# Token attention: PSUM placement for the first value projection, order of the sync engine's row-maximum transfers, timing of the ones rows, and position of the output copies in the ScalarE stream

A Trainium2 kernel in raw Bass, reviewed for correctness before it was run.

## The reference

~~~python
import numpy as np
import jax
import jax.numpy as jnp
def _softmax(x, axis=-1):
    return jax.nn.softmax(x, axis=axis)
def _gelu(x):
    return jax.nn.gelu(x, approximate=True)
def _silu(x):
    return jax.nn.silu(x)
def _sigmoid(x):
    return jax.nn.sigmoid(x)
def _layernorm(x, axis=-1, eps=1e-05):
    m = jnp.mean(x, axis=axis, keepdims=True)
    v = jnp.var(x, axis=axis, keepdims=True)
    return (x - m) / jnp.sqrt(v + eps)
def _scatter_add(tgt, idx, src, axis=0):
    return tgt.at[idx].add(src)
def _segment_sum(src, seg, n):
    return jax.ops.segment_sum(src, seg, n)
kernel_name = 'mk_audio_tower_d1_tok_audfeat512_r4_8bbcc0'
def setup_inputs(seed: int=0):
    np.random.seed(seed)
    _w = jnp.asarray
    def _rec_inputs():
        import jax
        import jax.numpy as jnp
        _rk = jax.random.key(seed)
        x = -0.000292821 + 1.00034 * jax.random.normal(jax.random.fold_in(_rk, 1), (8, 750, 128), jnp.float32)
        return x
    x = _rec_inputs()
    def _L0_tok_setup():
        import jax, jax.numpy as jnp
        import numpy as np
        from jax import lax
        N_HEAD = 8
        def _conv1d_valid(x, w):
            return lax.conv_general_dilated(x, w, window_strides=(1,), padding='VALID', dimension_numbers=('NWC', 'WIO', 'NWC'))
        def _proj(x, w, b, n_head):
            y = jax.nn.elu(_conv1d_valid(x, w) + b)
            B, L, D = y.shape
            y = y.reshape(B, L, n_head, D // n_head)
            return y.transpose(0, 2, 1, 3)
        key = jax.random.key(seed)
        ks = jax.random.split(key, 7)
        d_in, d_out, kern = (128, 128, 3)
        s = 0.05
        return {'x': jax.random.normal(ks[0], (4, 512, d_in), jnp.float32), 'WQ': jax.random.normal(ks[1], (kern, d_in, d_out), jnp.float32) * s, 'WK': jax.random.normal(ks[2], (kern, d_in, d_out), jnp.float32) * s, 'WV': jax.random.normal(ks[3], (kern, d_in, d_out), jnp.float32) * s, 'BQ': jax.random.normal(ks[4], (d_out,), jnp.float32) * s, 'BK': jax.random.normal(ks[5], (d_out,), jnp.float32) * s, 'BV': jax.random.normal(ks[6], (d_out,), jnp.float32) * s}
    _L0_tok_all = _L0_tok_setup()
    _L0_tok_in = {k: v for k, v in _L0_tok_all.items() if k in ('WQ', 'WK', 'WV', 'BQ', 'BK', 'BV')}
    del _L0_tok_all
    def _L0_attn_setup():
        import jax, jax.numpy as jnp
        import numpy as np
        DIM = 128
        QK_DIM = DIM // 8
        EXPAND_DIM = DIM * 2
        LN_EPS = 1e-05
        def _layer_norm(x):
            mu = jnp.mean(x, axis=-1, keepdims=True)
            var = jnp.mean(jnp.square(x - mu), axis=-1, keepdims=True)
            return (x - mu) * jax.lax.rsqrt(var + LN_EPS)
        key = jax.random.key(seed)
        k1, k2, k3 = jax.random.split(key, 3)
        B, N = (8, 512)
        x = jax.random.normal(k1, (B, N, DIM), dtype=jnp.float32)
        out_e = 2 * QK_DIM + 2 * EXPAND_DIM
        be = float(np.sqrt(6.0 / (DIM + out_e)))
        expand = jax.random.uniform(k2, (DIM, out_e), minval=-be, maxval=be, dtype=jnp.float32)
        bp = float(np.sqrt(6.0 / (EXPAND_DIM + DIM)))
        project = jax.random.uniform(k3, (EXPAND_DIM, DIM), minval=-bp, maxval=bp, dtype=jnp.float32)
        position_bias_mult = jnp.array(4.0, dtype=jnp.float32)
        return {'x': x, 'expand': expand, 'project': project, 'position_bias_mult': position_bias_mult}
    _L0_attn_all = _L0_attn_setup()
    _L0_attn_in = {k: v for k, v in _L0_attn_all.items() if k in ('expand', 'project', 'position_bias_mult')}
    del _L0_attn_all
    def _L0_ffn_setup():
        import jax, jax.numpy as jnp
        import numpy as np
        E = 64
        K = 2
        CAP = 128
        H = 128
        FFN = 512
        B, S = (8, 1024)
        key = jax.random.key(seed)
        ks = jax.random.split(key, 6)
        hidden_states = jax.random.normal(ks[0], (B, S, H), dtype=jnp.float32)
        router_w = jax.random.normal(ks[1], (E, H), dtype=jnp.float32) * (0.01 / np.sqrt(H))
        w1 = jax.random.normal(ks[2], (FFN, H), dtype=jnp.float32) * (1.0 / np.sqrt(H))
        b1 = jnp.zeros((FFN,), dtype=jnp.float32)
        w2 = jax.random.normal(ks[3], (H, FFN), dtype=jnp.float32) * (1.0 / np.sqrt(FFN))
        b2 = jnp.zeros((H,), dtype=jnp.float32)
        return {'hidden_states': hidden_states, 'router_w': router_w, 'w1': w1, 'b1': b1, 'w2': w2, 'b2': b2}
    _L0_ffn_all = _L0_ffn_setup()
    _L0_ffn_in = {k: v for k, v in _L0_ffn_all.items() if k in ('router_w', 'w1', 'b1', 'w2', 'b2')}
    del _L0_ffn_all
    return {'x': x, 'L0_tok_WQ': _L0_tok_in['WQ'], 'L0_tok_WK': _L0_tok_in['WK'], 'L0_tok_WV': _L0_tok_in['WV'], 'L0_tok_BQ': _L0_tok_in['BQ'], 'L0_tok_BK': _L0_tok_in['BK'], 'L0_tok_BV': _L0_tok_in['BV'], 'L0_attn_expand': _L0_attn_in['expand'], 'L0_attn_project': _L0_attn_in['project'], 'L0_attn_position_bias_mult': _L0_attn_in['position_bias_mult'], 'L0_ffn_router_w': _L0_ffn_in['router_w'], 'L0_ffn_w1': _L0_ffn_in['w1'], 'L0_ffn_b1': _L0_ffn_in['b1'], 'L0_ffn_w2': _L0_ffn_in['w2'], 'L0_ffn_b2': _L0_ffn_in['b2']}
def reference(x, L0_tok_WQ, L0_tok_WK, L0_tok_WV, L0_tok_BQ, L0_tok_BK, L0_tok_BV, L0_attn_expand, L0_attn_project, L0_attn_position_bias_mult, L0_ffn_router_w, L0_ffn_w1, L0_ffn_b1, L0_ffn_w2, L0_ffn_b2):
    import jax
    import jax.numpy as jnp
    def _L0_tok_ref(x, WQ, WK, WV, BQ, BK, BV):
        import jax, jax.numpy as jnp
        import numpy as np
        from jax import lax
        N_HEAD = 8
        def _conv1d_valid(x, w):
            return lax.conv_general_dilated(x, w, window_strides=(1,), padding='VALID', dimension_numbers=('NWC', 'WIO', 'NWC'))
        def _proj(x, w, b, n_head):
            y = jax.nn.elu(_conv1d_valid(x, w) + b)
            B, L, D = y.shape
            y = y.reshape(B, L, n_head, D // n_head)
            return y.transpose(0, 2, 1, 3)
        q = _proj(x, WQ, BQ, N_HEAD)
        k = _proj(x, WK, BK, N_HEAD)
        v = _proj(x, WV, BV, N_HEAD)
        dh = q.shape[-1]
        scores = jnp.einsum('bhqd,bhkd->bhqk', q, k) / jnp.sqrt(jnp.float32(dh))
        attn = jax.nn.softmax(scores, axis=-1)
        out = jnp.einsum('bhqk,bhkd->bhqd', attn, v)
        B, H, L, D = out.shape
        return out.transpose(0, 2, 1, 3).reshape(B, L, H * D)
    def _L0_attn_ref(x, expand, project, position_bias_mult):
        import jax, jax.numpy as jnp
        import numpy as np
        DIM = 128
        QK_DIM = DIM // 8
        EXPAND_DIM = DIM * 2
        LN_EPS = 1e-05
        def _layer_norm(x):
            mu = jnp.mean(x, axis=-1, keepdims=True)
            var = jnp.mean(jnp.square(x - mu), axis=-1, keepdims=True)
            return (x - mu) * jax.lax.rsqrt(var + LN_EPS)
        B, N, _ = x.shape
        nx = _layer_norm(x)
        h = nx @ expand
        q = h[..., :QK_DIM]
        k = h[..., QK_DIM:2 * QK_DIM]
        linear = h[..., 2 * QK_DIM:2 * QK_DIM + EXPAND_DIM]
        pre_gelu = h[..., 2 * QK_DIM + EXPAND_DIM:]
        gated = linear * jax.nn.gelu(pre_gelu, approximate=False)
        local = gated[..., :EXPAND_DIM - DIM]
        v = gated[..., EXPAND_DIM - DIM:]
        pos = jnp.arange(N)
        rel = (pos[None, :] - pos[:, None]).astype(x.dtype)
        causal = pos[None, :] <= pos[:, None]
        mask = jnp.where(causal, jax.nn.sigmoid(rel + position_bias_mult), -jnp.inf)
        logits = jnp.einsum('bqd,bkd->bqk', q, k) / jnp.sqrt(jnp.array(QK_DIM, dtype=x.dtype)) + mask
        scores = jax.nn.softmax(logits, axis=-1)
        attn = jnp.einsum('bqk,bkd->bqd', scores, v)
        return x + jnp.concatenate([local, attn], axis=-1) @ project
    def _L0_ffn_ref(hidden_states, router_w, w1, b1, w2, b2):
        import jax, jax.numpy as jnp
        import numpy as np
        E = 64
        K = 2
        CAP = 128
        H = 128
        FFN = 512
        B, S = (8, 1024)
        orig_shape = hidden_states.shape
        x = hidden_states.reshape(-1, orig_shape[-1])
        T = x.shape[0]
        N = T * K
        logits = jnp.einsum('th,eh->te', x, router_w)
        probs_full = jax.nn.softmax(logits, axis=-1)
        probs, idx = jax.lax.top_k(probs_full, K)
        flat_e = idx.reshape(-1)
        flat_p = probs.reshape(-1)
        order = jnp.argsort(flat_e, stable=True)
        sorted_e = flat_e[order]
        counts = jnp.zeros((E,), jnp.int32).at[flat_e].add(1)
        offsets = jnp.concatenate([jnp.zeros((1,), jnp.int32), jnp.cumsum(counts)[:-1]])
        pos = jnp.arange(N, dtype=jnp.int32) - offsets[sorted_e]
        keep = pos < CAP
        slot = sorted_e * CAP + jnp.minimum(pos, CAP - 1)
        dest = jnp.where(keep, slot, E * CAP)
        tok = order // K
        buf = jnp.zeros((E * CAP + 1, x.shape[-1]), x.dtype).at[dest].set(x[tok])
        buf = buf[:-1]
        h = jax.nn.gelu(jnp.einsum('nh,fh->nf', buf, w1) + b1, approximate=False)
        y = jnp.einsum('nf,hf->nh', h, w2) + b2
        gate = jnp.where(keep, flat_p[order], 0.0)
        contrib = y[jnp.minimum(slot, E * CAP - 1)] * gate[:, None]
        out = jnp.zeros_like(x).at[tok].add(contrib)
        return out.reshape(orig_shape)
    h = _L0_tok_ref(x, L0_tok_WQ, L0_tok_WK, L0_tok_WV, L0_tok_BQ, L0_tok_BK, L0_tok_BV)
    h = h + _L0_attn_ref(_layernorm(h, axis=-1), L0_attn_expand, L0_attn_project, L0_attn_position_bias_mult)
    h = h + _L0_ffn_ref(_layernorm(h, axis=-1), L0_ffn_router_w, L0_ffn_w1, L0_ffn_b1, L0_ffn_w2, L0_ffn_b2)
    return h
_drawn_inputs = setup_inputs
def setup_inputs(seed=0):
    import zlib
    import numpy as np
    out = dict(_drawn_inputs(seed))
    spreads = {'L0_ffn_b1': (0.0, 0.8), 'L0_ffn_b2': (0.0, 0.8)}
    factors = {'L0_tok_BK': 5.729, 'L0_ffn_router_w': 8.0, 'L0_ffn_w1': 7.506, 'L0_ffn_w2': 6.851}
    for name, (base, spread) in spreads.items():
        noise = np.random.default_rng([zlib.crc32(name.encode()), seed]).standard_normal(out[name].shape)
        drawn = base * np.exp(spread * noise) if base else spread * noise
        out[name] = jnp.asarray(drawn.astype(out[name].dtype))
    for name, factor in factors.items():
        out[name] = (out[name] * factor).astype(out[name].dtype)
    return out
~~~

## The kernel before

This version passed the check below.

Parts that the change does not touch are left out, as marked.

~~~python
from contextlib import ExitStack
import concourse.bass as bass
from concourse import mybir
F32 = mybir.dt.float32
BF16 = mybir.dt.bfloat16
U32 = mybir.dt.uint32
ALU = mybir.AluOpType
ACT = mybir.ActivationFunctionType
AX = mybir.AxisListType
P = 128
B, LX = 8, 750
TAPS = 3
L = LX - TAPS + 1
NT = -(-L // P)
LP = NT * P
REST = L - (NT - 1) * P
XREST = LX - (NT - 1) * P
HALF = L // 2
NH, DH = 8, 16
GH = 4
NG = NH // GH
KS = 6 * DH
KM = KS + 2
STEPS = NG * 2 * NT
LAG = 16
RING = 12
def rows(t):
    return P if t < NT - 1 else REST
def token_attention(nc, ctx, hall, x, wq, wk, wv, bq, bk, bv):
    def sb(name, shape, dt):
        return ctx.enter_context(nc.sbuf_tensor(name, shape, dt))
    def psum(name, shape, dt):
        return ctx.enter_context(nc.psum_tensor(name, shape, dt))
    def sem(name):
        return ctx.enter_context(nc.semaphore(name))
# ... lines 36 to 46 left out
    parts = {n: sb("parts_" + n, [P, 3, LP], BF16) for n in "qk"}
    q_rep = sb("q_rep", [KM, 2, NH, LP], BF16)
    k_rep = sb("k_rep", [KM, 2, NH, LP], BF16)
    v_z = sb("v_z", [P, 4 * P], F32)
    v_exp = sb("v_exp", [P, 4 * P], F32)
    v_neg = sb("v_neg", [P, 4 * P], F32)
    v_hat = sb("v_hat", [P, 2, NT * NH, 32], F32)
    probs = sb("probs", [P, RING, HALF], F32)
    out_T = sb("out_T", [P, NG, LP], F32)
    inv_sum = sb("inv_sum", [P, 2, 4 * GH], F32)
    neg_max = sb("neg_max", [P, NH * NT], F32)
    max_parts = sb("max_parts", [P, P], BF16)
    max_T = sb("max_T", [2 * GH * NT, P], BF16)
    ps_max = psum("ps_max", [P, 2, 2, 512], F32)
    ps_st = psum("ps_st", [P, 2, 512], F32)
    ps_pv = psum("ps_pv", [P, 512], F32)
    ps_misc = psum("ps_misc", [P, 512], F32)
    scratch = {n: nc.dram_tensor("scratch_" + n, (3, DH, NH, LP), BF16, kind="Internal").ap() for n in "qk"}
    loaded = sem("a_loaded")
    ident_set = sem("a_ident_set")
    ones_set = sem("a_ones_set")
    padded = sem("a_padded")
    x_loaded = sem("a_x_loaded")
# ... lines 70 to 73 left out
    qk_neg = sem("a_qk_neg")
    qk_elu = sem("a_qk_elu")
    part_1 = sem("a_part_1")
    qk_resid = sem("a_qk_resid")
    part_2 = sem("a_part_2")
    qk_split = sem("a_qk_split")
    ident_steps = sem("a_ident_steps")
    scr_done = sem("a_scr_done")
    rep_done = [sem(f"a_rep_done{g}") for g in range(NG)]
    sc_full = sem("b_sc_full")
    sc_max = sem("b_sc_max")
# ... lines 85 to 87 left out
    mx_copied = sem("b_mx_copied")
    mx_rows = [sem(f"b_mx_rows{g}") for g in range(NG)]
    v_full = sem("b_v_full")
    v_biased = sem("b_v_biased")
    v_exped = sem("b_v_exped")
    v_negd = sem("b_v_negd")
    v_ready = sem("b_v_ready")
    st_full = sem("c_st_full")
    p_ready = sem("c_p_ready")
    pv_done = sem("c_pv_done")
    pv_copied = sem("c_pv_copied")
    o_turned = sem("c_o_turned")
    o_inv = sem("c_o_inv")
    o_done = sem("c_o_done")
    block = ctx.enter_context(nc.Block())
    PADDED = 7
    LOOP0, LOOPS = 1, 3
    def run(eng, body):
        for it in (-1, 0):
            body(it, it % 2, (True, it >= 0, False))
        with eng.Fori(0, LOOPS) as r:
            for u in range(2):
                body(r * 2 + (LOOP0 + u), (LOOP0 + u) % 2, (True, True, True))
        for it in (B - 1, B):
            body(it, it % 2, (False, it < B, True))
    def probs_step(it, s, stages):
        _, b, b1 = stages
        if s < LAG:
            return (it - 1, s + STEPS - LAG) if b1 else None
        return (it, s - LAG) if b and s < STEPS else None
    def first_of(it):
        return isinstance(it, int) and it < 0
    def misc(it, task):
        return ps_max[:, task % 4 // 2, task % 2, :] if first_of(it) else ps_misc
    def wait_apart(eng, sem, value):
        if not isinstance(value, int):
            value = eng.to_reg(value)
            eng.wait_ge(loaded, 16 * 6)
        eng.wait_ge(sem, value)
    @block.sync
    def _(sp):
        sp.dma_start(x_in[:, 0:NT - 1, :], x[0, 0:(NT - 1) * P, :].rearrange("(t p) c -> p t c", p=P)).then_inc(x_loaded, 16)
        sp.dma_start(x_in[0:XREST, NT - 1, :], x[0, (NT - 1) * P:LX, :]).then_inc(x_loaded, 16)
        for n, w in (("q", wq), ("k", wk), ("v", wv)):
            sp.dma_start(w_sb[n][:, :, :], w.rearrange("t i o -> i t o")).then_inc(loaded, 16)
        for n, b in (("q", bq), ("k", bk)):
            sp.dma_start(b_col[n][:, :], b.rearrange("(c o) -> c o", o=1)).then_inc(loaded, 16)
        sp.dma_start(bv_row[:, :], bass.AP(tensor=bv.tensor, offset=0, ap=[[0, P], [1, P]])).then_inc(loaded, 16)
        def replicate(odd, g):
            gs = slice(GH * g, GH * g + GH)
            for n, rep in (("q", q_rep), ("k", k_rep)):
                for r0, n_terms in ((0, 3), (3 * DH, 2), (5 * DH, 1)):
                    part = {0: 0, 3 * DH: 1, 5 * DH: 2}[r0] if n == "q" else 0
                    step = 0 if n == "q" else DH * NH * LP
                    src = bass.AP(tensor=scratch[n].tensor, offset=part * DH * NH * LP + GH * g * LP,
                                  ap=[[step, n_terms], [NH * LP, DH], [1, GH * LP]])
                    sp.dma_start(rep[r0:r0 + n_terms * DH, odd, gs, :], src).then_inc(rep_done[g], 16)
        def maxima_rows(it, odd, g):
            wait_apart(sp, mx_copied, it * NG + g + 1)
            for j in range(2):
                sp.dma_start(q_rep[KS + j:KS + j + 1, odd, GH * g:GH * g + GH, :],
                             max_T[j * GH * NT:(j + 1) * GH * NT, :]).then_inc(mx_rows[g], 16)
        def body(it, odd, stages):
            a, b, b1 = stages
            nxt = 1 - odd
            if a and not (isinstance(it, int) and it < 0):
                wait_apart(sp, x_turned, (it + 1) * 2)
                sp.dma_start(x_in[:, 0:NT - 1, :],
                             x[bass.ds(it + 1, 1), 0:(NT - 1) * P, :].rearrange("b (t p) c -> p (b t) c", p=P)).then_inc(x_loaded, 16)
                sp.dma_start(x_in[0:XREST, NT - 1, :],
                             x[bass.ds(it + 1, 1), (NT - 1) * P:LX, :].rearrange("b p c -> p (b c)")).then_inc(x_loaded, 16)
            if b:
                if b1:
                    wait_apart(sp, o_done, it * 4)
                replicate(odd, 1)
            if b1:
                maxima_rows(it - 1, nxt, 1)
            if a:
                wait_apart(sp, qk_split, (it + 1) * 4 + 4)
                if not isinstance(it, int) or it >= 0:
                    wait_apart(sp, rep_done[1], (it + 1) * 96)
                else:
                    sp.wait_ge(padded, PADDED)
                for n in "qk":
                    for j in range(3):
                        sp.dma_start(scratch[n][j].rearrange("d h l -> h d l"), parts[n][:, j, :]).then_inc(scr_done, 16)
                if b:
                    maxima_rows(it, odd, 0)
                wait_apart(sp, scr_done, (it + 1) * 96 + 96)
                if b1:
                    wait_apart(sp, p_ready, (it - 1) * 96 + 48)
                replicate(nxt, 0)
            elif b:
                maxima_rows(it, odd, 0)
        run(sp, body)
    @block.gpsimd
    def _(pool):
        pool.memset(ident[:, :], 0.0).then_inc(ident_steps, 1)
        pool.wait_ge(ident_steps, 1)
        pool.affine_select(out=ident[:, :], in_=ident[:, :], compare_op=ALU.not_equal, fill=1.0, base=0,
                           pattern=[[-1, P]], channel_multiplier=1).then_inc(ident_steps, 1)
        pool.wait_ge(ident_steps, 2)
        pool.tensor_copy(ident_bf[:, :], ident[:, :]).then_inc(ident_set, 1)
        pool.wait_ge(ident_set, 1)
        def body(it, odd, stages):
            a, b, b1 = stages
            if a:
                for i in range(4):
                    n, hh = "qk"[i // 2], i % 2
                    cols = slice(HALF * hh, HALF * hh + HALF)
                    k = (it + 1) * 4 + i + 1
                    wait_apart(pool, part_1, k)
                    pool.tensor_tensor(resid[:, i % 2, :], elu_out[:, i % 2, :], parts[n][:, 0, cols], ALU.subtract).then_inc(qk_resid, 1)
                    wait_apart(pool, part_2, k)
                    pool.tensor_tensor(parts[n][:, 2, cols], resid[:, i % 2, :], parts[n][:, 1, cols], ALU.subtract).then_inc(qk_split, 1)
                for r, nt in ((0, 4), (1, 2)):
                    wait_apart(pool, v_exped, (it + 1) * 2 + r + 1)
                    if r or not first_of(it):
                        wait_apart(pool, v_ready, (it + 1) * 2 + r)
                    pool.tensor_scalar(v_neg[:, 0:nt * P], v_exp[:, 0:nt * P], 1.0, -1.0, ALU.min, ALU.add).then_inc(v_negd, 1)
            if first_of(it):
                pool.wait_ge(v_negd, 2)
                pool.memset(k_rep[KS:KM, :, :, :], 1.0).then_inc(ones_set, 1)
                pool.wait_ge(ones_set, 1)
        run(pool, body)
    @block.scalar
    def _(act):
        act.wait_ge(loaded, 16 * 6)
        def body(it, odd, stages):
            a, b, b1 = stages
            nxt = 1 - odd
            def before(s):
                if a and s in (2, 3):
                    r = s - 2
                    lo, hi = (0, 4 * P) if r == 0 else (4 * P, LX)
                    act.wait_ge(x_turned, (it + 1) * 2 + r + 1)
                    act.copy(xT[:, nxt, lo:hi], misc(it, r)[:, 0:hi - lo]).then_inc(xT_ready, 1)
                if a and s in (4, 6, 8, 10):
                    i = (s - 4) // 2
                    act.wait_ge(qk_full, (it + 1) * 4 + i + 1)
                    if i >= 2 or not first_of(it):
                        act.wait_ge(qk_neg, (it + 1) * 4 + i - 1)
                    act.activation(elu_exp[:, i % 2, :], misc(it, 2 + i)[:, 0:HALF], ACT.Exp,
                                   bias=b_col["qk"[i // 2]][:, 0:1]).then_inc(qk_exp, 1)
                if a and s in (6, 8, 10, 12):
                    i = (s - 6) // 2
                    act.wait_ge(qk_elu, (it + 1) * 4 + i + 1)
                    if not first_of(it) and i % 2 == 0:
                        act.wait_ge(scr_done, (it + 1) * 96)
                    act.copy(parts["qk"[i // 2]][:, 0, HALF * (i % 2):HALF * (i % 2) + HALF], elu_out[:, i % 2, :]).then_inc(part_1, 1)
                if a and s in (7, 9, 11, 13):
                    i = (s - 7) // 2
                    act.wait_ge(qk_resid, (it + 1) * 4 + i + 1)
                    act.copy(parts["qk"[i // 2]][:, 1, HALF * (i % 2):HALF * (i % 2) + HALF], resid[:, i % 2, :]).then_inc(part_2, 1)
                first_half = (s - LAG + STEPS - 8) % STEPS
                if first_half % 6 == 0 and (b1 if s < LAG + 8 else b):
                    i, cb = first_half // 6, it - 1 if s < LAG + 8 else it
                    act.wait_ge(pv_done, cb * STEPS + 6 * i + 6)
                    act.copy(out_T[:, i // 2, HALF * (i % 2):HALF * (i % 2) + HALF], ps_pv[:, 0:HALF]).then_inc(pv_copied, 1)
                if (b and s == 13) or (b1 and s == 1):
                    g, mb = (0, it) if s == 13 else (1, it - 1)
                    act.wait_ge(mx_turned, mb * NG + g + 1)
                    if g:
                        act.wait_ge(mx_rows[0], mb * 32 + 32)
                    elif b1:
                        act.wait_ge(mx_rows[1], (mb - 1) * 32 + 32)
                    act.copy(max_T[:, :], ps_misc[0:2 * GH * NT, 0:P // 2].bitcast(BF16)).then_inc(mx_copied, 1)
                if a and s in (18, 22):
                    r, nt = ((0, 4), (1, 2))[(s - 18) // 4]
                    act.wait_ge(v_biased, (it + 1) * 2 + r + 1)
                    if r or not first_of(it):
                        act.wait_ge(v_negd, (it + 1) * 2 + r)
                    act.activation(v_exp[:, 0:nt * P], v_z[:, 0:nt * P], ACT.Exp).then_inc(v_exped, 1)
            for s in range(STEPS):
                before(s)
                if (c := probs_step(it, s, stages)):
                    cb, cs = c
                    kt = cs % NT
                    for j in range(GH):
                        n = GH * cs + j
                        act.wait_ge(st_full, cb * 96 + n + 1)
                        if j == 0 and not (isinstance(cb, int) and cb == 0 and cs < 3):
                            act.wait_ge(pv_done, cb * STEPS + cs - 2)
                        act.activation(probs[0:rows(kt), n % RING, :], ps_st[0:rows(kt), n % 2, 0:HALF], ACT.Exp,
                                       scale=DH ** -0.5).then_inc(p_ready, 1)
        run(act, body)
    @block.vector
    def _(dve):
        for n in "qk":
            dve.memset(parts[n][:, :, L:LP], 0.0).then_inc(padded, 1)
        dve.memset(out_T[:, :, L:LP], 1.0).then_inc(padded, 1)
        dve.memset(neg_max[:, :], 0.0).then_inc(padded, 1)
        dve.memset(max_parts[:, :], 0.0).then_inc(padded, 1)
        dve.memset(inv_sum[:, :, :], 1.0).then_inc(o_done, 4)
        dve.memset(v_hat[:, :, :, DH:32], 0.0).then_inc(padded, 1)
        dve.wait_ge(padded, PADDED - 1)
        dve.memset(v_hat[:, :, :, DH:DH + 1], 1.0).then_inc(padded, 1)
        dve.wait_ge(loaded, 16 * 6)
        def body(it, odd, stages):
            a, b, b1 = stages
            nxt = 1 - odd
            def outputs(i, r):
                nt, k = ((4, 2)[r], 2 * i + r)
                dve.wait_ge(o_turned, (it - 1) * 4 + k + 1)
                o = ps_misc[:, 0:nt * P].rearrange("p (n d) -> p n d", d=32)
                dve.reciprocal(inv_sum[:, r, 0:nt * GH], o[:, :, DH]).then_inc(o_inv, 1)
                dve.wait_ge(o_inv, (it - 1) * 4 + k + 1)
                h = hall[:, bass.ds((it - 1) * LP + 4 * r * P, nt * P)].rearrange("p (t c) -> p t c", c=P)
                dve.tensor_tensor(h[:, :, GH * DH * i:GH * DH * (i + 1)].rearrange("p t (n d) -> p t n d", d=DH),
                                  o[:, :, 0:DH].rearrange("p (t n) d -> p t n d", t=nt),
                                  inv_sum[:, r, 0:nt * GH].rearrange("p (t n) -> p t n", t=nt).unsqueeze(3).broadcast_to([P, nt, GH, DH]),
                                  ALU.mult).then_inc(o_done, 1)
            def maxima(mb, g):
                w = GH * NT
                dve.wait_ge(sc_max, mb * 48 + 24 * g + 24)
                if not (isinstance(mb, int) and mb == 0 and g == 0):
                    dve.wait_ge(mx_turned, mb * NG + g)
                dve.tensor_copy(max_parts[:, 0:w], neg_max[:, w * g:w * g + w]).then_inc(mx_hi, 1)
                dve.wait_ge(mx_hi, mb * NG + g + 1)
                dve.tensor_tensor(max_parts[:, w:2 * w], neg_max[:, w * g:w * g + w], max_parts[:, 0:w], ALU.subtract).then_inc(mx_split, 1)
            def before(s):
                if a and s in (5, 7, 9, 11):
# ... lines 310 to 312 left out
                    dve.wait_ge(qk_neg, (it + 1) * 4 + i + 1)
                    if i >= 2 or not first_of(it):
                        dve.wait_ge(qk_split, (it + 1) * 4 + i - 1)
                    dve.scalar_tensor_tensor(elu_out[:, i % 2, :], misc(it, 2 + i)[:, 0:HALF], b_col["qk"[i // 2]][:, 0:1],
                                             elu_neg[:, i % 2, :], ALU.add, ALU.max).then_inc(qk_elu, 1)
                if b and s == 12:
                    maxima(it, 0)
                if b1 and s == 0:
                    maxima(it - 1, 1)
                if b1 and s in (15, 16):
                    outputs(0, s - 15)
                if b1 and s in (LAG + 3, LAG + 4):
                    outputs(1, s - LAG - 3)
                if a and s in (19, 23):
                    r, nt = ((0, 4), (1, 2))[(s - 19) // 4]
                    dve.wait_ge(v_negd, (it + 1) * 2 + r + 1)
                    if b1 and r == 0:
                        dve.wait_ge(pv_done, it * STEPS)
                    dve.tensor_tensor(v_hat[:, nxt, 4 * r * NH:(4 * r + nt) * NH, 0:DH],
                                      v_z[:, 0:nt * P].rearrange("p (n d) -> p n d", d=DH),
                                      v_neg[:, 0:nt * P].rearrange("p (n d) -> p n d", d=DH), ALU.max).then_inc(v_ready, 1)
                if a and s in (17, 21):
                    r, nt = ((0, 4), (1, 2))[(s - 17) // 4]
                    dve.wait_ge(v_full, (it + 1) * 2 + r + 1)
                    if r or not first_of(it):
                        dve.wait_ge(v_ready, (it + 1) * 2 + r)
                    dve.tensor_tensor(v_z[:, 0:nt * P].rearrange("p (n d) -> p n d", d=P),
                                      misc(it, 6 + r)[:, 0:nt * P].rearrange("p (n d) -> p n d", d=P),
                                      bv_row[:, :].unsqueeze(1).broadcast_to([P, nt, P]), ALU.add).then_inc(v_biased, 1)
            for s in range(STEPS):
                before(s)
                if b:
                    for n in (2 * s, 2 * s + 1):
                        g, t, j = n // 24, n % 24 // GH, n % GH
                        col = (g * GH + j) * NT + t
                        dve.wait_ge(sc_full, it * 48 + n + 1)
                        dve.tensor_reduce(neg_max[0:rows(t), col:col + 1], ps_max[0:rows(t), n % 2, :, 0:HALF],
                                          AX.XY, ALU.max, negate=True).then_inc(sc_max, 1)
        run(dve, body)
    @block.tensor
    def _(pe):
        pe.wait_ge(ident_set, 1)
        def body(it, odd, stages):
            a, b, b1 = stages
            nxt = 1 - odd
            tenants = {}
            if not first_of(it):
                tenants[0] = (v_biased, it * 2 + 2) if a or b else (o_done, it * 4)
            def take(task, reader, value):
                k = task % 4 if first_of(it) else 0
                if k in tenants:
                    pe.wait_ge(*tenants[k])
                tenants[k] = (reader, value)
                return misc(it, task)
            def constants():
                pe.wait_ge(padded, PADDED)
                pe.wait_ge(ones_set, 1)
            def scores_T(cb, cs, j):
                g, qh, kt = cs // 12, cs % 12 // NT, cs % NT
                n, h = GH * cs + j, GH * g + j
                slot = odd if cb is it else nxt
                if not (isinstance(cb, int) and cb == 0 and n < 2):
                    pe.wait_ge(p_ready, cb * 96 + n - 1)
                if cs % 12 == 0 and j == 0:
                    pe.wait_ge(mx_rows[g], cb * 32 + 32)
                pe.matmul(ps_st[0:rows(kt), n % 2, 0:HALF], k_rep[0:KM, slot, h, kt * P:kt * P + rows(kt)],
                          q_rep[0:KM, slot, h, qh * HALF:qh * HALF + HALF], start=True, stop=True).then_inc(st_full, 1)
            def scores(n):
                g, t, j = n // 24, n % 24 // GH, n % GH
                h = GH * g + j
                if n >= 2 or not isinstance(it, int) or it > 0:
                    pe.wait_ge(sc_max, it * 48 + n - 1)
                if n % 24 == 0:
                    pe.wait_ge(rep_done[g], it * 96 + 96)
                for hh in range(2):
                    last = pe.matmul(ps_max[0:rows(t), n % 2, hh, 0:HALF], q_rep[0:KS, odd, h, t * P:t * P + rows(t)],
                                     k_rep[0:KS, odd, h, hh * HALF:hh * HALF + HALF], start=True, stop=True)
                last.then_inc(sc_full, 1)
            def apply(cb, s):
                g, kt = s // 12, s % NT
                slot = odd if cb is it else nxt
                pe.wait_ge(p_ready, cb * 96 + 4 * s + 4)
                if s == 0:
                    pe.wait_ge(v_ready, cb * 2 + 2)
                if kt == 0 and not (isinstance(cb, int) and cb == 0 and s == 0):
                    pe.wait_ge(pv_copied, cb * 4 + s // NT)
                for j in range(GH):
                    n = GH * s + j
                    last = pe.matmul(ps_pv[32 * j:32 * j + 32, 0:HALF], v_hat[0:rows(kt), slot, kt * NH + GH * g + j, :],
                                     probs[0:rows(kt), n % RING, :], start=(kt == 0), stop=(kt == NT - 1),
                                     tile_position=(0, 32 * j))
                last.then_inc(pv_done, 1)
            def turn_outputs(g, r):
                nt = (4, 2)[r]
                bank = take(0, o_done, it * 4 + 2 * g + r + 1)
                pe.wait_ge(pv_copied, (it - 1) * 4 + 2 * g + 2)
                for t in range(nt):
                    last = pe.transpose(bank[:, t * P:(t + 1) * P], out_T[:, g, (4 * r + t) * P:(4 * r + t + 1) * P], ident[:, :])
                last.then_inc(o_turned, 1)
            def turn_maxima(mb, g):
                bank = take(0, mx_copied, mb * NG + g + 1)
                pe.wait_ge(mx_split, mb * NG + g + 1)
                pe.transpose(bank[:, 0:P // 2].bitcast(BF16), max_parts[:, :], ident_bf[:, :]).then_inc(mx_turned, 1)
            def after(s):
                if b1 and s == 0:
                    turn_maxima(it - 1, 1)
                if a and s in (1, 2):
# ... lines 420 to 422 left out
                    for t in ((0, 1, 2, 3), (4, 5))[s - 1]:
                        n = P if t < NT - 1 else XREST
                        last = pe.transpose(bank[:, (t % 4) * P:(t % 4) * P + n], x_in[0:n, t, :], ident[0:n, 0:n])
                    last.then_inc(x_turned, 1)
                if a and s in (3, 5, 7, 9):
                    i = (s - 3) // 2
                    bank = take(2 + i, qk_elu, (it + 1) * 4 + i + 1)
                    if i == 0:
                        if first_of(it):
                            pe.wait_ge(loaded, 16 * 6)
                        pe.wait_ge(xT_ready, (it + 1) * 2 + 2)
# ... lines 434 to 438 left out
                if b and s == 12:
                    turn_maxima(it, 0)
                if b1 and s in (14, 15):
                    turn_outputs(0, s - 14)
                if b1 and s in (LAG + 2, LAG + 3):
                    turn_outputs(1, s - LAG - 2)
                if a and s in (16, 20):
                    r, nt = ((0, 4), (1, 2))[(s - 16) // 4]
                    bank = take(6 + r, v_biased, (it + 1) * 2 + r + 1)
                    for t in range(4 * r, 4 * r + nt):
                        for tap in range(TAPS):
                            last = pe.matmul(bank[0:rows(t), (t % 4) * P:(t % 4 + 1) * P], xT[:, nxt, tap + t * P:tap + t * P + rows(t)],
                                             w_sb["v"][:, tap, :], start=(tap == 0), stop=(tap == TAPS - 1))
                    last.then_inc(v_full, 1)
            if b and not b1:
                constants()
            for s in range(STEPS):
                c = probs_step(it, s, stages)
                if c:
                    scores_T(*c, 0)
                if b:
                    scores(2 * s)
                if c:
                    scores_T(*c, 1)
                if LAG <= s < LAG + 2:
                    if b1:
                        apply(it - 1, s - LAG + STEPS - 2)
                elif c:
                    apply(c[0], c[1] - 2)
                if c:
# ... lines 469 to 475 left out
QK = 16
E2 = 256
NE, CAP = 64, 128
FFN = 512
NF = FFN // P
EPS = 1e-5
NEG = -1e30
PLACES = ([("scores", i) for i in range(NT)] + [("turn3", 0), ("logits", 0)] + [("ffn1", 0), ("ffn1", 1)]
# ... lines 484 to 486 left out
SLOT = {place: n % 4 for n, place in enumerate(PLACES)}
def gated_units(nc, ctx, hall, expand, project, pos_mult, router_T, w1_T, b1, w2_T, b2, out):
    def sb(name, shape, dt):
        return ctx.enter_context(nc.sbuf_tensor(name, shape, dt))
    def sem(name):
        return ctx.enter_context(nc.semaphore(name))
# ... lines 493 to 510 left out
    bias_fac = sb("bias_fac", [P, L], F32)
    take_out = sb("take_out", [KS, 2, 2], F32)
    half_neg = sb("half_neg", [P, NT], F32)
    mv2 = sb("mv2", [P, NT, 2], F32)
# ... lines 515 to 519 left out
    nx2T = sb("nx2T", [P, LP], F32)
    part_a = sb("part_a", [KS, L], BF16)
    left_a = sb("left_a", [KS, L], F32)
    part_b = sb("part_b", [KS, L], BF16)
    qk_rep = sb("qk_rep", [KM, 2, LP], BF16)
    gel = sb("gel", [P, 4, P], F32)
    vals = sb("vals", [P, NT, P + 1], F32)
# ... lines 527 to 562 left out
    slots = ctx.enter_context(nc.psum_tensor("slots", [P, 4, 1024], F32))
# ... lines 564 to 567 left out
    N_SETUP = 35
    S = {n: sem("g_" + n) for n in (
# ... lines 570 to 585 left out
    def wait_apart(eng, sem, value):
        if not isinstance(value, int):
            value = eng.to_reg(value)
            eng.wait_ge(loaded, 16 * 8)
        eng.wait_ge(sem, value)
    def first(it, at):
        return isinstance(it, int) and it <= at
    @block.sync
    def _(sp):
        for dst, src in ((expand_sb[:, :], expand), (project_sb[:, :, :], project.rearrange("(a p) n -> p a n", a=2)),
                         (router_sb[:, :], router_T), (w1_sb[:, :], w1_T), (w2_sb[:, :, :], w2_T.rearrange("(f p) n -> p f n", f=NF)),
                         (b1_col[:, :], b1), (b2_row[:, :], bass.AP(tensor=b2.tensor, offset=0, ap=[[0, P], [1, P]])),
                         (mult_col[:, :], bass.AP(tensor=pos_mult.tensor, offset=0, ap=[[0, P], [1, 1]]))):
            sp.dma_start(dst, src).then_inc(loaded, 16)
        def body(it, stages):
            _, y, z = stages
            if y:
                wait_apart(sp, S["y_maxT"], it + 1)
                for j in range(2):
                    sp.dma_start(qk_rep[KS + j:KS + j + 1, 0, :], nmax_T[j * NT:(j + 1) * NT, :]).then_inc(S["y_rows"], 16)
            if z:
                wait_apart(sp, S["z_out"], it)
# ... lines 608 to 614 left out
    def _(pool):
# ... lines 616 to 644 left out
        step(pool.memset(nmax_parts[:, :], 0.0))
        step(pool.memset(qk_rep[KS:KM, 1, :], 1.0))
        pool.wait_ge(loaded, 16 * 8)
        step(pool.tensor_scalar(mult_col[:, :], mult_col[:, :], -1.0, None, ALU.mult))
# ... lines 649 to 656 left out
        def chain(sem, per, n, k, ins):
            ins.then_inc(sem, 1)
            wait_apart(pool, sem, n * per + k + 1)
        def body(it, stages):
            x, y, z = stages
            if z:
                n = it - 1
# ... lines 664 to 737 left out
    def _(act):
# ... lines 739 to 742 left out
        act.wait_ge(loaded, 16 * 8)
        def body(it, stages):
            x, y, z = stages
            if z:
                n = it - 1
                act.wait_ge(S["z_turned"], n + 1)
                if not first(it, 1):
                    act.wait_ge(S["z_f1"], n * NF)
                act.copy(nx3T[:, :], slots[:, SLOT["turn3", 0], 0:LP]).then_inc(S["z_nx3T"], 1)
                for f in range(NF):
                    act.wait_ge(S["z_f1"], n * NF + f + 1)
# ... lines 754 to 758 left out
                    if y and f == 1:
                        maxima(it)
            elif y:
                maxima(it)
            if y:
# ... lines 764 to 776 left out
            if x:
                n = it + 1
                act.wait_ge(S["x_turned"], n + 1)
                act.copy(nx2T[:, :], slots[:, SLOT["turn2", 0], 0:LP]).then_inc(S["x_nx2T"], 1)
            if y:
                act.wait_ge(S["y_turned"], it + 1)
                act.copy(attT[:, :], slots[:, SLOT["turn_att", 0], 0:LP]).then_inc(S["y_attT"], 1)
            if x:
                n = it + 1
                for j in range(2):
                    act.wait_ge(S["x_qk"], n * 2 + j + 1)
                    if n_prev(it, j):
                        act.wait_ge(S["x_rep"], n * 2 + j)
                    act.copy(part_a[:, :].rearrange("p (a l) -> p a l", a=2),
                             slots[0:KS, SLOT["qk", j], :].rearrange("p (a l) -> p a l", a=2)[:, :, 0:HALF]).then_inc(S["x_part_a"], 1)
                    act.wait_ge(S["x_left"], n * 2 + j + 1)
                    act.copy(part_b[:, :], left_a[:, :]).then_inc(S["x_part_b"], 1)
                for j, (t0, nt) in enumerate(((0, 4), (4, 2))):
                    act.wait_ge(S["x_val"], n * 2 + j + 1)
# ... lines 796 to 804 left out
        def n_prev(it, j):
            return j or not first(it, -1)
        def maxima(it):
            act.wait_ge(S["y_turned_max"], it + 1)
            if not first(it, 0):
                act.wait_ge(S["y_rows"], it * 32)
            act.copy(nmax_T[:, :], slots[0:2 * NT, SLOT["turn_max", 0], 0:P // 2].bitcast(BF16)).then_inc(S["y_maxT"], 1)
        run(act, body)
    @block.vector
    def _(dve):
# ... lines 815 to 821 left out
        dve.wait_ge(setup, N_SETUP)
        def body(it, stages):
            x, y, z = stages
            if z:
                n = it - 1
# ... lines 827 to 927 left out
            def split(j):
                n = it + 1
                z_ps = slots[0:KS, SLOT["qk", j], :].rearrange("p (a l) -> p a l", a=2)[:, :, 0:HALF]
                dve.wait_ge(S["x_part_a"], n * 2 + j + 1)
                dve.scalar_tensor_tensor(left_a[:, :].rearrange("p (a l) -> p a l", a=2), part_a[:, :].rearrange("p (a l) -> p a l", a=2),
                                         take_out[:, j, 0:1], z_ps, ALU.mult, ALU.add).then_inc(S["x_left"], 1)
                dve.wait_ge(S["x_part_b"], n * 2 + j + 1)
                dve.scalar_tensor_tensor(qk_rep[0:KS, j, 0:L], part_b[:, :], take_out[:, j, 1:2], left_a[:, :],
                                         ALU.mult, ALU.add).then_inc(S["x_rep"], 1)
            if x:
# ... lines 938 to 958 left out
    def _(pe):
# ... lines 960 to 962 left out
        tenants = {}
        def body(it, stages):
            x, y, z = stages
            if not first(it, 0) and not (isinstance(it, int) and it > B - 1):
                for place, reader, value in ((("values", 0), "x_vals", it * 2 + 1), (("values", 1), "x_vals", it * 2 + 2),
                                             (("local", 0), "x_localT", it * 2 + 1), (("local", 1), "x_localT", it * 2 + 2)):
                    tenants[SLOT[place]] = (S[reader], value)
            def take(name, i, reader, value):
# ... lines 971 to 973 left out
                tenants[k] = (S[reader], value)
                return slots[:, k, :]
            def pieces(lo, hi):
                return [(a, min(b, hi)) for a, b in ((lo, 512), (512, 1024)) if a < min(b, hi)] if lo < 512 else [(lo, hi)]
            def turn(slot, src):
                for t in range(NT):
                    last = pe.transpose(slot[:, t * P:(t + 1) * P], src[:, t, :], ident[:, :])
                return last
            def ffn1(f):
                n = it - 1
# ... lines 984 to 988 left out
            if y:
                for t in range(NT):
# ... lines 991 to 994 left out
                    for a, b in pieces(0, w):
                        diag = b == w
                        last = pe.matmul(o[0:rows(t), a:b], qk_rep[0:KS, 0, t * P:t * P + rows(t)], qk_rep[0:KS, 1, a:b],
                                         start=True, stop=not diag)
                        if diag:
# ... lines 1000 to 1021 left out
            if y:
                for k in range(NT):
# ... lines 1024 to 1027 left out
                    for a, b in pieces(0, w):
                        diag = a == 0
                        last = pe.matmul(o[0:rows(k), a:b], qk_rep[0:KM, 1, k * P:k * P + rows(k)], qk_rep[0:KM, 0, k * P + a:k * P + b],
                                         start=True, stop=not diag)
                        if diag:
# ... lines 1033 to 1108 left out
def build(nc, x, wq, wk, wv, bq, bk, bv, expand, project, pos_mult, router_T, w1_T, b1, w2_T, b2, out):
    with ExitStack() as whole:
        hall = whole.enter_context(nc.sbuf_tensor("hall", [P, B * LP], F32))
# ... lines 1112 to 1115 left out
def kernel(**inputs):
# ... lines 1117 to 1135 left out
    args = [nc.dram_tensor(n, a.shape, mybir.dt.from_np(a.dtype), kind="ExternalInput").ap() for n, a in arrays.items()]
    args.append(nc.dram_tensor("out_h", (B, L, P), F32, kind="ExternalOutput").ap())
# ... lines 1138 to 1140 left out
~~~

## The change

The change lets the first batch's score matmuls start sooner by taking the prologue's value projection out of the `ps_max` banks and into `ps_st[:, 0, :]`, and by setting the ones rows of `k_rep` right after the q/k split. The sync engine now sends group 0's row maxima before it waits for the q/k split and writes the scratch. ScalarE copies each finished `ps_pv` half out in the same step in which its last accumulating matmul is issued, just before that step's fourth exponential, so that TensorE finds the bank free when it opens the next accumulation.

~~~diff
--- before.py
+++ after.py
@@ -117,9 +117,11 @@
         return (it, s - LAG) if b and s < STEPS else None
     def first_of(it):
         return isinstance(it, int) and it < 0
     def misc(it, task):
-        return ps_max[:, task % 4 // 2, task % 2, :] if first_of(it) else ps_misc
+        if not first_of(it):
+            return ps_misc
+        return ps_max[:, task % 4 // 2, task % 2, :] if task < 6 else ps_st[:, 0, :]
     def wait_apart(eng, sem, value):
         if not isinstance(value, int):
             value = eng.to_reg(value)
             eng.wait_ge(loaded, 16 * 6)
@@ -161,8 +163,10 @@
                     wait_apart(sp, o_done, it * 4)
                 replicate(odd, 1)
             if b1:
                 maxima_rows(it - 1, nxt, 1)
+            if b:
+                maxima_rows(it, odd, 0)
             if a:
                 wait_apart(sp, qk_split, (it + 1) * 4 + 4)
                 if not isinstance(it, int) or it >= 0:
                     wait_apart(sp, rep_done[1], (it + 1) * 96)
@@ -170,16 +174,12 @@
                     sp.wait_ge(padded, PADDED)
                 for n in "qk":
                     for j in range(3):
                         sp.dma_start(scratch[n][j].rearrange("d h l -> h d l"), parts[n][:, j, :]).then_inc(scr_done, 16)
-                if b:
-                    maxima_rows(it, odd, 0)
                 wait_apart(sp, scr_done, (it + 1) * 96 + 96)
                 if b1:
                     wait_apart(sp, p_ready, (it - 1) * 96 + 48)
                 replicate(nxt, 0)
-            elif b:
-                maxima_rows(it, odd, 0)
         run(sp, body)
     @block.gpsimd
     def _(pool):
         pool.memset(ident[:, :], 0.0).then_inc(ident_steps, 1)
@@ -199,17 +199,17 @@
                     wait_apart(pool, part_1, k)
                     pool.tensor_tensor(resid[:, i % 2, :], elu_out[:, i % 2, :], parts[n][:, 0, cols], ALU.subtract).then_inc(qk_resid, 1)
                     wait_apart(pool, part_2, k)
                     pool.tensor_tensor(parts[n][:, 2, cols], resid[:, i % 2, :], parts[n][:, 1, cols], ALU.subtract).then_inc(qk_split, 1)
+                if first_of(it):
+                    pool.wait_ge(qk_split, 4)
+                    pool.memset(k_rep[KS:KM, :, :, :], 1.0).then_inc(ones_set, 1)
+                    pool.wait_ge(ones_set, 1)
                 for r, nt in ((0, 4), (1, 2)):
                     wait_apart(pool, v_exped, (it + 1) * 2 + r + 1)
                     if r or not first_of(it):
                         wait_apart(pool, v_ready, (it + 1) * 2 + r)
                     pool.tensor_scalar(v_neg[:, 0:nt * P], v_exp[:, 0:nt * P], 1.0, -1.0, ALU.min, ALU.add).then_inc(v_negd, 1)
-            if first_of(it):
-                pool.wait_ge(v_negd, 2)
-                pool.memset(k_rep[KS:KM, :, :, :], 1.0).then_inc(ones_set, 1)
-                pool.wait_ge(ones_set, 1)
         run(pool, body)
     @block.scalar
     def _(act):
         act.wait_ge(loaded, 16 * 6)
@@ -238,13 +238,8 @@
                 if a and s in (7, 9, 11, 13):
                     i = (s - 7) // 2
                     act.wait_ge(qk_resid, (it + 1) * 4 + i + 1)
                     act.copy(parts["qk"[i // 2]][:, 1, HALF * (i % 2):HALF * (i % 2) + HALF], resid[:, i % 2, :]).then_inc(part_2, 1)
-                first_half = (s - LAG + STEPS - 8) % STEPS
-                if first_half % 6 == 0 and (b1 if s < LAG + 8 else b):
-                    i, cb = first_half // 6, it - 1 if s < LAG + 8 else it
-                    act.wait_ge(pv_done, cb * STEPS + 6 * i + 6)
-                    act.copy(out_T[:, i // 2, HALF * (i % 2):HALF * (i % 2) + HALF], ps_pv[:, 0:HALF]).then_inc(pv_copied, 1)
                 if (b and s == 13) or (b1 and s == 1):
                     g, mb = (0, it) if s == 13 else (1, it - 1)
                     act.wait_ge(mx_turned, mb * NG + g + 1)
                     if g:
@@ -257,15 +252,30 @@
                     act.wait_ge(v_biased, (it + 1) * 2 + r + 1)
                     if r or not first_of(it):
                         act.wait_ge(v_negd, (it + 1) * 2 + r)
                     act.activation(v_exp[:, 0:nt * P], v_z[:, 0:nt * P], ACT.Exp).then_inc(v_exped, 1)
+            def copy_outputs(s):
+                cs = (s - LAG) % STEPS
+                if cs % NT == 1 and (b1 if s <= LAG + 1 else b):
+                    cb, i = (it - 1, cs // NT - 1) if s < LAG else (it, cs // NT - 1)
+                    if i < 0:
+                        cb, i = cb - 1, NG * 2 - 1
+                    if isinstance(cb, int) and cb < 0:
+                        return
+                    act.wait_ge(pv_done, cb * STEPS + NT * i + NT)
+                    act.copy(out_T[:, i // 2, HALF * (i % 2):HALF * (i % 2) + HALF], ps_pv[:, 0:HALF]).then_inc(pv_copied, 1)
             for s in range(STEPS):
                 before(s)
-                if (c := probs_step(it, s, stages)):
+                c = probs_step(it, s, stages)
+                if not c:
+                    copy_outputs(s)
+                if c:
                     cb, cs = c
                     kt = cs % NT
                     for j in range(GH):
                         n = GH * cs + j
+                        if j == GH - 1:
+                            copy_outputs(s)
                         act.wait_ge(st_full, cb * 96 + n + 1)
                         if j == 0 and not (isinstance(cb, int) and cb == 0 and cs < 3):
                             act.wait_ge(pv_done, cb * STEPS + cs - 2)
                         act.activation(probs[0:rows(kt), n % RING, :], ps_st[0:rows(kt), n % 2, 0:HALF], ACT.Exp,
@@ -355,25 +365,28 @@
         def body(it, odd, stages):
             a, b, b1 = stages
             nxt = 1 - odd
             tenants = {}
-            if not first_of(it):
+            if not (isinstance(it, int) and it <= 0):
                 tenants[0] = (v_biased, it * 2 + 2) if a or b else (o_done, it * 4)
             def take(task, reader, value):
-                k = task % 4 if first_of(it) else 0
+                k = (4 if task >= 6 else task % 4) if first_of(it) else 0
                 if k in tenants:
                     pe.wait_ge(*tenants[k])
                 tenants[k] = (reader, value)
                 return misc(it, task)
             def constants():
                 pe.wait_ge(padded, PADDED)
                 pe.wait_ge(ones_set, 1)
+                pe.wait_ge(qk_elu, 4)
             def scores_T(cb, cs, j):
                 g, qh, kt = cs // 12, cs % 12 // NT, cs % NT
                 n, h = GH * cs + j, GH * g + j
                 slot = odd if cb is it else nxt
                 if not (isinstance(cb, int) and cb == 0 and n < 2):
                     pe.wait_ge(p_ready, cb * 96 + n - 1)
+                elif n == 0:
+                    pe.wait_ge(v_biased, 2)
                 if cs % 12 == 0 and j == 0:
                     pe.wait_ge(mx_rows[g], cb * 32 + 32)
                 pe.matmul(ps_st[0:rows(kt), n % 2, 0:HALF], k_rep[0:KM, slot, h, kt * P:kt * P + rows(kt)],
                           q_rep[0:KM, slot, h, qh * HALF:qh * HALF + HALF], start=True, stop=True).then_inc(st_full, 1)
~~~

## The check

The check is the build for the chip, then a run in the instruction-level simulator with its race detector on. The run must end, and the outputs must be finite and agree with the reference within bounds. The ways it can end:

A. it passes
B. a data race: two accesses to the same memory (SBUF, PSUM or DRAM) that nothing orders, a PSUM bank conflict among them
C. a semaphore race: a wait that different increments can meet, or an increment or clear that is not ordered with a wait and can change what the wait sees
D. deadlock or hang: instructions wait on each other for ever, whether the build finds the cycle, the simulator stops, or the run times out
E. NaN or inf turns up in an output or on the way
F. wrong values: finite, but they differ from the reference by more than the check allows
G. a read of memory that was never written or still holds another tile's data, or an access out of bounds
H. the build refuses the kernel: no space, an operand or instruction that the hardware rules do not allow, or a check of the builder such as low-precision accumulation
I. the chip stops the program with an error

## The review, before the run

Constants: NT=6, STEPS=24, LAG=16. Trips are it=-1, 0, a loop over 1..6, then 7 and 8. The omitted lines are taken as unchanged.

**Output copies (least trusted).** `cs % NT == 1` selects four steps:
- s=5 (cs=13, i=1), s=11 (cs=19, i=2) and s=17 (cs=1, so i=-1 becomes i=3 of batch it-1).
- s=23 (cs=7, i=0 of batch it).

Guards:
- it=-1 copies nothing.
- it=0 copies only at s=23.
- it=7 copies i=0 of batch 7 at s=23.
- it=8 copies i=1 and i=2, then i=3 at s=17 through `if not c`.

Each batch therefore gets four copies, in order.

The waits are `pv_done` at cb*24+6, +12, +18 and +24. TensorE issues applies 5, 11, 17 and 23 at s=23, 5, 11 and 17, before `scores_T(*c, 2)` if the omitted tail follows the visible pattern. ScalarE's j=2 already needs that matmul, so the wait before j=3 closes no cycle. The next apply with kt==0 comes one step later and waits `pv_copied` at cb*4+1, +2, +3 or the next batch's +0, which matches.

**out_T reuse.** i=0 of batch it is now written at s=23 of the same trip. Batch it-1's group 0 was transposed at s=14 and 15. The `pv_done` increment of apply 5 follows those transposes in TensorE order, and the Trainium skill's TensorE page says matmuls finish in program order. Group 1 is read at s=18 and 19, after `pv_copied` reaches (it-1)*4+4. It is next written at s=11 of the following trip.

**Prologue PSUM.** Tasks 6 and 7 share `ps_st[:, 0, :]` under tenant key 4, so task 7 waits `v_biased` ≥ 1. The first later writer is `scores_T(0, 0, 0)`, which takes `elif n == 0: pe.wait_ge(v_biased, 2)`. n=1 uses the other bank, and n=2 waits `p_ready`.

The last tile writes 108 rows while VectorE reads 128. Task 6 already filled all 512 columns, and `ps_misc` shows the same pattern at it=0, which passed.

**ps_max at it=0.** `ones_set` no longer implies that the value path is done, but that path has left `ps_max`. `pe.wait_ge(qk_elu, 4)` covers the q/k readers, because the Exp reads precede `qk_neg` and then `qk_elu`. The xT copies were already awaited through `xT_ready`.

**Tenant dropped at it=0.** Nothing used `ps_misc` during it=-1, so the first transposes there need no wait. From it=1 on the seed is unchanged.

**Sync queue.** `maxima_rows(it, odd, 0)` now waits `mx_copied` ≥ 2*it+1, which ScalarE raises at s=13.
- Nothing before s=13 needs this trip's scratch or `replicate(nxt, 0)`. The `scr_done` wait at s=6 and 10 is (it+1)*96, the previous trip's total.
- Group 1's rows, the x load and `replicate(odd, 1)` stay ahead of it.
- The older readers of those `q_rep` rows, batch it-2, are closed by the previous trip's `p_ready` wait of (it-2)*96+48 and by `o_done` ≥ it*4.
- `max_T` reuse still waits `mx_rows[0]`.
- Scratch reuse still waits `rep_done[1]`. Group 0's scratch readers are ordered through TensorE's `rep_done[0]` wait, ahead of the q/k matmuls that lead to `qk_split`.

**GpSimd.** The memset waits `qk_split` 4, which GpSimd has raised itself, then `ones_set`. It touches partitions 96 and 97 only, apart from the replicated rows 0..95. `v_neg` reuse is still ordered by `v_ready`.

**Semaphores and numerics.** Each new wait is on a semaphore with one producing engine. `mx_rows` is awaited only at full multiples of 32. Arithmetic, shapes and dtypes are the same; there is no new allocation.

The places that could still hide a fault are the step-17 wraparound of the copy and the shared `ps_st` bank. Both close by count.

Chances: A 90%, B 4%, C 1%, D 2%, E 0.5%, F 1%, G 0.5%, H 0.5%, I 0.5%.

Forecast: A

## The result

The version passed the check.

## An earlier try

An earlier version of this change read memory that it had not written, or went out of bounds:

~~~text
RuntimeError: Attempt to read data for psum tensor ps_st (id: 2) accessed memory that's partially uninitialized
~~~

From that version to this one:

~~~diff
--- before.py
+++ after.py
@@ -114,19 +114,19 @@
         _, b, b1 = stages
         if s < LAG:
             return (it - 1, s + STEPS - LAG) if b1 else None
         return (it, s - LAG) if b and s < STEPS else None
     def first_of(it):
         return isinstance(it, int) and it < 0
     def misc(it, task):
         if not first_of(it):
             return ps_misc
-        return ps_max[:, task % 4 // 2, task % 2, :] if task < 6 else ps_st[:, task - 6, :]
+        return ps_max[:, task % 4 // 2, task % 2, :] if task < 6 else ps_st[:, 0, :]
     def wait_apart(eng, sem, value):
         if not isinstance(value, int):
             value = eng.to_reg(value)
             eng.wait_ge(loaded, 16 * 6)
         eng.wait_ge(sem, value)
     @block.sync
     def _(sp):
         sp.dma_start(x_in[:, 0:NT - 1, :], x[0, 0:(NT - 1) * P, :].rearrange("(t p) c -> p t c", p=P)).then_inc(x_loaded, 16)
         sp.dma_start(x_in[0:XREST, NT - 1, :], x[0, (NT - 1) * P:LX, :]).then_inc(x_loaded, 16)
@@ -363,19 +363,19 @@
     def _(pe):
         pe.wait_ge(ident_set, 1)
         def body(it, odd, stages):
             a, b, b1 = stages
             nxt = 1 - odd
             tenants = {}
             if not (isinstance(it, int) and it <= 0):
                 tenants[0] = (v_biased, it * 2 + 2) if a or b else (o_done, it * 4)
             def take(task, reader, value):
-                k = (task if task >= 6 else task % 4) if first_of(it) else 0
+                k = (4 if task >= 6 else task % 4) if first_of(it) else 0
                 if k in tenants:
                     pe.wait_ge(*tenants[k])
                 tenants[k] = (reader, value)
                 return misc(it, task)
             def constants():
                 pe.wait_ge(padded, PADDED)
                 pe.wait_ge(ones_set, 1)
                 pe.wait_ge(qk_elu, 4)
             def scores_T(cb, cs, j):
~~~

## Which parts matter

Each of these was run through the same check:

- the change without its part at lines 203 to 211 (from `for r, nt in ((0, 4), (1, 2)):`) of the kernel before: passed the check
- the change without its part at lines 370 to 376 (from `def scores_T(cb, cs, j):`) of the kernel before: passed the check

## Why

**Value projection in `ps_st`.** The earlier try decides this place. L = 748, so `REST` is 748 - 640 = 108. Task 7 of trip -1 projects tiles 4 and 5. Tile 4 writes 128 rows in columns 0..127, and tile 5 writes 108 rows in columns 128..255. VectorE reads `misc(it, 6 + r)[:, 0:nt * P]`, which is 128 rows by 256 columns.

With `ps_st[:, task - 6, :]`, task 7 was the first writer of bank 1. Rows 108..127 of columns 128..255 were therefore still unwritten when VectorE read them, which matches the message about `ps_st`. Now both tasks use `ps_st[:, 0, :]`, and task 6 has already filled all 512 columns with four full tiles.

The 20 rows hold old finite sums. They go no further than `v_z`, `v_hat` and their neighbours, because `apply` reads `v_hat[0:rows(kt), ...]`. The kernel before had the same cover: task 7 shared a `ps_max` bank with task 3, whose readers take 128 rows by `HALF` columns.

**Sharing one bank.** The second half of the fix is `k = (4 if task >= 6 else task % 4)`. Under key 4, task 7 waits `v_biased` ≥ 1, so VectorE has read task 6 first. With separate keys and one bank, nothing visible would hold task 7 back from overwriting task 6 (not run).

**First score matmuls.** Part 370 to 376 holds `pe.wait_ge(v_biased, 2)`. By its line span it also appears to hold `pe.wait_ge(qk_elu, 4)`, which is inserted just before line 370. Without this part the kernel passed, so other waits already give the order:
- `scores(0)` waits `rep_done[0]`. That follows `scr_done`, then `qk_split` 4, then `part_1` 4, before which ScalarE waited `qk_elu` 4.
- `scores_T(0, 0, 0)` waits `mx_rows[0]`, which follows `mx_copied` 1. ScalarE raises that in trip 0, after its trip -1 wait for `v_biased` 2.

**Ones rows.** Without part 203 to 211 the kernel also passed, with the memset after `v_negd` 2 as before. Moving it is a matter of timing. The rows are partitions 96 and 97, apart from the replicated 0..95, and `constants()` still waits `ones_set`.

**Output copies.** `cs % NT == 1` selects steps 5, 11, 17 and 23, each waiting for the half finished in that step. Step 17 of trip 8 has the `apply` and the copy but no `scores_T`, no exponential and no later `apply`. Elsewhere TensorE issues the finishing `apply` after `scores_T(*c, 1)`, ScalarE issues the copy after its third exponential of the step, and one step later `apply` with `kt == 0` waits `pv_copied`.

Putting the copy one step later at the same j could deadlock. TensorE would stand at `pv_copied`, and ScalarE's third exponential, earlier in its stream than the copy, could need a later TensorE matmul. This rests on the left-out tail of the step loop (not run).

**Sync queue.** `maxima_rows(it, odd, 0)` now precedes the scratch writes. It waits for `mx_copied` from ScalarE's step 13. Before that step ScalarE waits `scr_done` only at (it + 1) * 96, the previous trip's total. The x load, `replicate(odd, 1)` and group 1's rows come earlier in the queue, so nothing it waits for lies behind it.

**Not settled.** The sync move, the copy move and the dropped tenant at trip 0 were not run apart, so for them the pass shows only that the whole holds.

## On a chip

The simulator refuses a read of unwritten PSUM, while the PSUM page of the Trainium skill says nothing resets PSUM data between kernels of one process, so a slip like the earlier try's would be expected to read leftover bytes (zeros in a process's first kernel) on a chip without that refusal. Here those rows stop at `v_hat[0:rows(kt), ...]`, as the code shows. Whether the new order saves any time is shown by nothing here.

## The review in hindsight

The forecast was right. The step that decided it is under "Prologue PSUM": "The last tile writes 108 rows while VectorE reads 128. Task 6 already filled all 512 columns". That is exactly the place where the earlier try failed, and the review tied it to the shared key 4 and its wait on `v_biased`.

One point is incomplete, though not wrong. The review lets the two new TensorE waits carry the order: "takes `elif n == 0: pe.wait_ge(v_biased, 2)`" and "`pe.wait_ge(qk_elu, 4)` covers the q/k readers". The run without that part passed. The `rep_done[0]` wait in `scores` and the `mx_rows[0]` wait in `scores_T` already imply both. The review named similar chains for the sync queue and did not follow them here.

## What to carry to other kernels

When a matmul output is moved to another PSUM bank, compare the rows and columns it writes with those its reader takes, and find which earlier write covered the difference in the old bank. A short last tile read at full height passes here only while some earlier write has filled the rest, and the extra rows must also be kept out of the result. When two tasks then share one bank, check that the bookkeeping of who must be awaited gives them one key as well. A wait added beside such a move may be redundant, so follow the older waits back before calling it the thing that orders the accesses.
